# A change to a kernel

A Trainium2 kernel in raw Bass. Each change is traced through the code before it is run; then its result is given, and at the end why.

## The kernel

This version passes the check below. Parts that the changes do not touch are left out, as marked.

~~~python
from contextlib import ExitStack
import math
import concourse.bass as bass
from concourse import mybir
F32 = mybir.dt.float32
BF16 = mybir.dt.bfloat16
I16 = mybir.dt.int16
I32 = mybir.dt.int32
U32 = mybir.dt.uint32
ALU = mybir.AluOpType
ACT = mybir.ActivationFunctionType
X = mybir.AxisListType.X
P = 128
TILES = 14
EARLY = 10
ACT_TILES = 4
# ... lines 17 to 24 left out
RING = 4
# ... lines 26 to 32 left out
GROUP = 512
# ... lines 34 to 43 left out
class At:
    def __init__(self, k, mul, off):
        self.k, self.mul, self.off = k, mul, off
    def number(self, lead=0):
        return self.k * self.mul + (self.off + lead)
    def slot(self, lead=0, ring=None):
        return (self.off + lead) % (ring or self.mul)
    def landed(self, dmas, lead=0, ring=None):
        ring = ring or self.mul
        return self.k * (16 * dmas * (self.mul // ring)) + 16 * dmas * ((self.off + lead) // ring + 1)
class Ticks:
    def __init__(self, sem, names, back):
        self.sem, self.names, self.back, self.at = sem, names.split(), back, 0
# ... lines 57 to 61 left out
    def value(self, name, at, lead=0):
        n = len(self.names)
        return at.k * (n * at.mul) + ((at.off + lead + self.back) * n + self.names.index(name) + 1)
    def wait(self, eng, name, at, lead=0):
        eng.wait_ge(self.sem, self.value(name, at, lead))
# ... lines 67 to 74 left out
        self.at = self.names.index(ahead[0]) if ahead else 0
# ... lines 76 to 82 left out
        self.at = n if then else 0
def build(nc, x, src_t, dst, W, att_src, att_dst, g_bias, g_gamma, g_beta, Wr, br, W1, b1, W2, b2,
          f_gamma, f_beta, out, N, E):
    D = x.shape[1]
    H, C = att_src.shape
    NE, _, F = W1.shape
    KD, KF = D // P, F // P
    chunks, STEPS, BLOCKS, GROUPS = sizes(N, E)
# ... lines 91 to 93 left out
    TW = AD + H
# ... lines 95 to 104 left out
    QB = GROUP // P
# ... lines 106 to 114 left out
    with ExitStack() as ctx:
        def sb(name, shape, dt=F32):
            return ctx.enter_context(nc.sbuf_tensor(name, shape, dt))
        def sem(name):
            return ctx.enter_context(nc.semaphore(name))
        bank = [ctx.enter_context(nc.psum_tensor(f"bank{i}", [P, 512], F32)) for i in range(8)]
# ... lines 121 to 129 left out
        ones = sb("ones", [P, P])
# ... lines 131 to 209 left out
        wr_sb = sb("wr_sb", [P, KD, NE])
        rt = sb("rt", [1, 16, NE])
        top_i = sb("top_i", [1, NE], U32)
        top_ii = sb("top_ii", [1, NE], I32)
        wtop = sb("wtop", [P, 2])
        b1_sb = sb("b1_sb", [P, 2, KF])
        b2_sb = sb("b2_sb", [P, 2, D])
        b2_w = sb("b2_w", [P, D])
        fst = sb("fst", [P, QB, 6])
        fmv = sb("fmv", [P, QB, 2])
        ft = sb("ft", [P, QB])
        fv = sb("fv", [P, QB])
        fh = sb("fh", [P, QB])
        fq = sb("fq", [P, QB])
        flat_msg = msg[:, :, :, :].rearrange("p a t c -> p (a t c)")
        flat_rows = rows[:, :, :, :].rearrange("p a t c -> p (a t c)")
        flat_oh = oh[:, :, :, :].rearrange("p a t n -> p (a t n)")
        def part(flat, at, *shape):
            names = "abcd"[:len(shape)]
            assert at + math.prod(shape) <= flat.shape[1]
            return flat[:, at:at + math.prod(shape)].rearrange(
                f"p ({' '.join(names)}) -> p {' '.join(names)}", **dict(zip(names, shape)))
        n_in, n_row, n_xT = PAIR_RING * 2 * D, PAIR_RING * 2 * TW, 4 * KD * P
        x_in = part(flat_msg, 0, PAIR_RING, 2, D)
        row_out = part(flat_msg, n_in, PAIR_RING, 2, TW)
        xT = part(flat_msg, n_in + n_row, 2, 2, KD, P)
        w_att = part(flat_msg, n_in + n_row + n_xT, KD, 2, D)
        hT = part(flat_msg, 0, 2 * KF, GROUP)
        fxn = part(flat_msg, 2 * TILES * HC1 - 3 * QB * D, 3, QB, D)
        assert 2 * TILES * HC1 - 3 * QB * D >= max(TILES * HC1, 2 * KF * GROUP)
        slot_size, n_w = TILES * TW, 2 * KD * F
        EP = chunks * TILES
        wide = flat_rows[:, 0:EP].bitcast(I32)
        x_idx = flat_oh[:, 0:chunks * TILES].bitcast(I32)
        assert 2 * EP <= GATHERS * TW
        x_parts = [slice(i, min(i + X_BATCH, chunks)) for i in range(0, chunks, X_BATCH)]
        x_ring = X_SLOT * (RING - 1) // X_BATCH
        slot_parts = X_SLOT // X_BATCH
# ... lines 248 to 262 stand in the diff
        s_x = [sem(f"s_x{i}") for i in range(PAIR_RING)]
        s_tab = [sem(f"s_tab{i}") for i in range(PAIR_RING)]
        s_pad = sem("s_pad")
        s_sched = sem("s_sched")
        s_wide = sem("s_wide")
        s_narrow = sem("s_narrow")
# ... lines 269 to 272 left out
        s_win = [sem(f"s_win{i}") for i in range(RING)]
        s_xidx = sem("s_xidx")
        s_xrow = [sem(f"s_xrow{i}") for i in range(x_ring)]
        s_xsrc = [sem(f"s_xsrc{i}") for i in range(x_ring)]
        s_xrest = sem("s_xrest")
        s_xe = [sem(f"s_xe{i}") for i in range(2)]
# ... lines 279 to 285 stand in the diff
        s_stored = sem("s_stored")
        s_const = sem("s_const")
        s_pool = sem("s_pool")
        s_setup = sem("s_setup")
        s_once = sem("s_once")
        s_exp = sem("s_exp")
# ... lines 292 to 294 left out
        s_sp_held = sem("s_sp_held")
# ... lines 296 to 299 left out
        MSGS = [f"msg{i}" for i in range((TILES - ACT_TILES) // 2)]
        dve2 = Ticks(sem("dve2"), """
# ... lines 302 to 306 left out
        act2 = Ticks(sem("act2"), """oh_b* we we_act carry msgs0 ln2 y2 asrc^ msgs rexp acc carried nT oh* xrow xT wself selfm ln1 y1 xln xrstd""", 6)
        pe2 = Ticks(sem("pe2"), "nodemax* agg lT^ nT xrow xT lastT^ turned^ expand* carry half", 6)
        fin = At(0, 1, 0)
# ... lines 310 to 312 left out
        HID = [f"h{i}" for i in range(2 * KF)]
        def each(name, n=4):
            return " ".join(f"{name}_{i}" for i in range(n))
# ... lines 316 to 323 left out
        psX = [bank[i][:, :].rearrange("p (b k n) -> p b k n", b=2, k=KD) for i in (0, 1)]
        psH = [bank[i][:, 0:D + 2 * H] for i in (2, 3, 6, 7)]
        psW = bank[4][:, 0:D + 2 * H]
        psS = bank[5]
        psT, psR, psM = bank[0][0:SR, 0:P], bank[0][:, P:P + SR], bank[0][:, P + SR:P + 4 * SR]
        psO = [bank[i][:, :].bitcast(BF16)[:, 0:TILES // 2 * P] for i in (1, 2)]
        psE = bank[3][:, 0:3 * 2 * H * TILES]
        psA = bank[4][:, 0:HC1]
        psC = bank[5][0:1, 0:AW]
        psXT = [bank[5][:, 320:320 + P], bank[6][:, 328:328 + P]]
        psXR = bank[6][:, 64:64 + D + H]
        psV = bank[6][:, 0:TILES * H].rearrange("p (t h) -> p t h", h=H)
        psN = bank[7][:, 0:KD * (P + 1)].rearrange("p (k n) -> p k n", k=KD)
        psU = [bank[i][:, :] for i in range(PF)]
        psAl, psGa = [u[:, 0:HG] for u in psU], [u[:, HG:] for u in psU]
        psBe = [bank[i][:, :].rearrange("p (m n) -> p m n", m=2) for i in (4, 5)]
        psY = [bank[i][:, :].rearrange("p (q d) -> p q d", d=D) for i in (6, 7)]
        N_ATT = 3
        N_WX = N_ATT + 1
        N_LOWS = N_WX + 10
        N_DIAG = N_LOWS + 1 + 2 * 9 + 4
# ... lines 345 to 354 stand in the diff
        block = ctx.enter_context(nc.Block())
        def row(v):
            return v.rearrange("(a d) -> a d", a=1)
        def head_cols(ap):
            return ap.rearrange("p (h c) -> p h c", h=H)
        def over(ap, n):
            return ap.unsqueeze(len(ap.shape)).to_broadcast([*ap.shape, n])
        def hold(eng, counted, at=None):
            if at is None or not isinstance(at.k, int):
                eng.sem_inc(counted, 1)
        def four(k, step):
            for j in range(RING):
                step(At(k, RING, j + 1), -2, 5)
        def far_rounds(eng, total, step, long=False, left=0):
            end = left * RING + 3
            with eng.If(total > SURE * RING + 3):
                with eng.Fori(SURE - left, (STEPS - 3) // RING - left, WALK) as far:
                    with eng.If(far * RING + end < total):
                        with nc.Fori(far, far + WALK, engines=[eng.engine], hint_back_edge=long) as k:
# ... lines 374 to 376 left out
        def walk(eng, total, step, long=False, **final):
            early = eng.value_load(tot_i[0:1, 1:2], min_val=(SURE - 1) * RING + 3, max_val=STEPS - RING)
            for j in range(-4, 1):
                step(At(0, RING, j), -j, 5)
            for n in range(1, (SURE - 1) * RING + 1):
                step(At(0, RING, n), -2, 5)
            far_rounds(eng, total, step, long, left=1)
            for j in range(RING):
                step(At(early // RING, RING, j + 1), -2, 5, **(final if j == RING - 1 else {}))
        def among(lo, hi):
            return [lo <= lag <= hi for lag in (-2, -1, 0, 1, 2, 3, 4, 5)]
        def behind(total):
            return [At(total // RING, RING, j) for j in (1, 2, 3)]
        def each_pair(begin, end):
            return [At(p // PAIR_RING, PAIR_RING, p % PAIR_RING) for p in range(begin, end)]
        def pair_ahead(c):
            return (c - X_AHEAD) * PAIRS // chunks
        def stage(c):
            c = (c + x_turn * X_BATCH) % (x_ring * X_BATCH)
            return (c // X_SLOT + 1) * slot_size + c % X_SLOT * D
        def parts_of(slot):
            return [len(x_parts) - x_ring + (slot - 1) * slot_parts + j for j in range(slot_parts)]
        def x_rows_out(part):
            return (x_src.rearrange("(q i) d -> q (i d)", i=chunks)[:, part.start * D:part.stop * D],
                    flat_rows[:, bass.ds(stage(part.start), (part.stop - part.start) * D)])
# ... lines 402 to 411 left out
        def steps_to_run(eng):
            eng.wait_ge(s_setup, N_SETUP)
            return eng.value_load(tot_i[0:1, 0:1], min_val=SURE * RING + 3, max_val=STEPS)
        @block.sync
        def _(sp):
            sp.dma_start(wx[:, :, 0:D], W.rearrange("(k p) n -> p k n", p=P)).then_inc(s_w, 16)
            def load_pair(at, lead):
                sp.dma_start(x_in[:, at.slot(lead), :, :],
                             x[bass.ds(at.number(lead) * PAIR, PAIR), :].rearrange("(p b) d -> p b d", b=2))\
                  .then_inc(s_x[at.slot(lead)], 16)
            for b in range(3):
                load_pair(At(0, PAIR_RING, 0), b)
            sp.wait_ge(s_setup, 1)
# ... lines 425 to 427 left out
            for i, v in enumerate((g_bias, g_gamma, g_beta)):
                sp.dma_start(g_aff[:, i, :], row(v).to_broadcast([P, D])).then_inc(s_aff, 16)
            sp.dma_start(wr_sb[:, :, :], Wr.rearrange("(k p) e -> p k e", p=P)).then_inc(s_fwr, 16)
            sp.dma_start(rt[:, 0, :], row(br)).then_inc(s_fwr, 16)
            def store_pair(at, lead):
                p1_act.wait(sp, "lg1", at, lead)
                hold(sp, s_sp_held, at)
                sp.dma_start(table[bass.ds(at.number(lead) * PAIR, PAIR), :].rearrange("(p b) c -> p b c", b=2),
                             row_out[:, at.slot(lead), :, :]).then_inc(s_tab[at.slot(lead)], 16)
            def store_x(i):
                landed = sum(p.stop - p.start for p in x_parts[i % x_ring:i + 1:x_ring])
                sp.wait_ge(s_xrow[i % x_ring], 16 * landed)
                hold(sp, s_sp_held)
                sp.dma_start(*x_rows_out(x_parts[i])).then_inc(s_xsrc[i % x_ring], 16)
            def pair(at, more, stores=True):
                if more:
                    p1_pe.wait(sp, "T*", at, -2)
                    hold(sp, s_sp_held, at)
                    p1_dve.wait(sp, "stats*", at, -2)
                    hold(sp, s_sp_held, at)
# ... lines 448 to 464 left out
            def load_edges(at):
                slot = at.slot(1)
                c = entry(1, at, 5, chunks - 1)
                sp.dma_start(idx[slot][:, :], src_t[bass.ds(c * P, P), :]).then_inc(s_idx[slot], 16)
            def load_dst(slot, c):
                sp.dma_start(dst_s[:, slot, :], dst16.rearrange("(t o e) -> t o e", o=1, e=P)
                             [bass.ds(c * TILES, TILES), :, :].to_broadcast([TILES, R5, P])).then_inc(s_dst[slot], 16)
                sp.dma_start(dst_b[:, slot, :], dst16.rearrange("(a e) -> a e", e=CHUNK)
                             [bass.ds(c, 1), :].to_broadcast([P, CHUNK])).then_inc(s_dst[slot], 16)
            def load_window(at, lead):
                slot = at.slot(lead)
                w = entry(0, at, lead, N)
                sp.dma_start(tab_w[:, slot, :], table[bass.ds(w, P), :]).then_inc(s_win[slot], 16)
                sp.dma_start(x_w[:, slot, :], x[bass.ds(w, P), :]).then_inc(s_win[slot], 16)
            def store_xn(at, slot):
                w = entry(0, at, 0, N)
                sp.dma_start(xn_rows[bass.ds(w, P), :], xn[:, slot, :]).then_inc(s_xn, 16)
                sp.dma_start(xn_cols[:, :, bass.ds(w, P)].rearrange("k p n -> p k n"), xn_t[:, slot, :, :])\
                  .then_inc(s_xn, 16)
            def load_x(slot, c):
                sp.dma_start(xe[:, slot, :], x_src[bass.ds(c * P, P), :]).then_inc(s_xe[slot], 16)
            def step(at, lo, hi):
                before, prev, own, ahead, far, to_row, to_turn, to_load = among(lo, hi)
                if to_load:
                    dve2.wait(sp, "xstat", at, -1)
                    hold(sp, s_sp_held, at)
                    pe2.wait(sp, "xT", at, -1)
                    hold(sp, s_sp_held, at)
                    load_x(at.slot(5, 2), entry(1, at, 5, chunks - 1))
                if ahead:
                    sp.wait_ge(s_rows[at.slot(1)], rows_landed(at, 1))
                    hold(sp, s_sp_held, at)
                    load_edges(at)
                if far:
                    dve2.wait(sp, "ohT^", at)
                    hold(sp, s_sp_held, at)
                    load_dst(at.slot(0, 2), entry(1, at, 4, chunks - 1))
                if prev:
                    sp.wait_ge(s_mid, at.k * (16 * RING) + 16 * (at.off + 1))
                    hold(sp, s_sp_held, at)
                if prev:
                    dve2.wait(sp, "xmid", at)
                    hold(sp, s_sp_held, at)
                    w = entry(0, at, -1, N)
                    sp.dma_start(x_mid[bass.ds(w, P), :], x_o[:, at.slot(-1, 2), 0:D]).then_inc(s_mid, 16)
                    if ahead:
                        load_window(at, 3)
                if before:
                    sp.wait_ge(s_xn, at.k * (32 * RING) + 32 * (at.off + 1))
                    hold(sp, s_sp_held, at)
                    dve2.wait(sp, "xn", at)
                    hold(sp, s_sp_held, at)
                    act2.wait(sp, "nT", at)
                    hold(sp, s_sp_held, at)
                    store_xn(At(at.k, at.mul, at.off - 2), at.slot(0, 2))
# ... lines 520 to 527 left out
            hold(sp, s_sp_held)
# ... lines 529 to 531 left out
            for j in range(RING):
                pairs(IDX_AT[j], IDX_AT[j + 1])
                c = sp.value_load(step_tab[0:1, 1, TAB_LEAD + j:TAB_LEAD + j + 1], min_val=0, max_val=chunks - 1)
                sp.dma_start(idx[j][:, :], src_t[bass.ds(c * P, P), :]).then_inc(s_idx[j], 16)
# ... lines 536 to 539 left out
            for i, p in enumerate(x_parts):
# ... lines 541 to 543 left out
            hold(sp, s_sp_held)
            for j in range(2):
                load_dst(j, sp.value_load(step_tab[0:1, 1, TAB_LEAD + j:TAB_LEAD + j + 1], min_val=0, max_val=chunks - 1))
            x_left(sp, range(len(x_parts) - x_ring, len(x_parts)))
            load_x(0, sp.value_load(step_tab[0:1, 1, TAB_LEAD:TAB_LEAD + 1], min_val=0, max_val=chunks - 1))
# ... lines 549 to 551 left out
            def loop_step(at, lo, hi):
                step(at, lo, hi)
                if lo >= 1:
                    load_window(At(0, RING, 0), RING - lo)
                if lo == 1:
                    for i, v in enumerate((f_gamma, f_beta)):
# ... lines 558 to 561 left out
                    for r, n in col_pads:
                        sp.dma_start(xn_cols[:, :, r:r + n].rearrange("k p n -> p k n"),
                                     zeros[:, 0:n].unsqueeze(1).to_broadcast([P, KD, n])).then_inc(s_pad, 16)
                if lo == 0:
                    sp.wait_ge(s_pad, 16 * (2 * len(pads) + len(col_pads)))
                    hold(sp, s_sp_held, at)
            walk(sp, total, loop_step)
            ahead_of_last, last, over_last = behind(total)
            step(ahead_of_last, -2, 0)
            def load_rows(at, lead, to, rows_of):
                sp.dma_start(to[:, at.slot(lead), :, :],
                             rows_of[bass.ds(at.number(lead) * GROUP, GROUP), :].rearrange("(q p) d -> p q d", p=P))\
                  .then_inc(s_fx[at.slot(lead)], 16)
            def load_cols(at, lead):
                sp.dma_start(fxT[:, at.slot(lead), :, :],
                             xn_cols[:, :, bass.ds(at.number(lead) * GROUP, GROUP)].rearrange("k p n -> p k n"))\
# ... lines 578 to 580 left out
                load_rows(at, lead, fxn, xn_rows)
                load_rows(at, lead, fx, x_mid)
            dve2.wait(sp, MSGS[-1], last, -2)
            hold(sp, s_sp_held)
            act2.wait(sp, "msgs", last, -2)
            hold(sp, s_sp_held)
# ... lines 587 to 592 stand in the diff
                load_cols(At(0, 3, 0), g)
                load_rows(At(0, 3, 0), g, fxn, xn_rows)
            step(over_last, -2, -1)
            fin_act.wait(sp, "nT", fin)
            hold(sp, s_sp_held)
            sp.wait_ge(s_xn, (total + 2) * 32)
            hold(sp, s_sp_held)
            store_xn(last, 0)
            for slot in range(RING):
                for sem_, n in ((s_idx, (total + (RING - 1 + RING - 1 - slot)) // RING * 16),
                                (s_win, (total + (1 + RING - 1 - slot)) // RING * 32)):
                    sp.wait_ge(sem_[slot], n)
                    hold(sp, s_sp_held)
            for slot in range(2):
                sp.wait_ge(s_dst[slot], (total + (1 + 2 - slot)) // 2 * 32)
                hold(sp, s_sp_held)
                sp.wait_ge(s_xe[slot], (total + (RING - slot)) // 2 * 16)
                hold(sp, s_sp_held)
# ... lines 611 to 620 stand in the diff
                sp.dma_start(w2_sb[:, i, :, :],
                             W2[bass.ds(e, 1), :, :].rearrange("o (k p) f -> p (o k) f", p=P)).then_inc(s_fw2, 16)
                sp.dma_start(b2_sb[:, i, :], b2[bass.ds(e, 1), :].to_broadcast([P, D])).then_inc(s_fw2, 16)
            sp.wait_ge(s_mid, (total + 2) * 16)
            hold(sp, s_sp_held)
            sp.wait_ge(s_xn, (total + 3) * 32)
            hold(sp, s_sp_held)
            sp3.credit(sp)
            with sp.Fori(0, (GROUPS - 1) // 6) as k:
                for j in range(6):
                    at3, at2 = At(k * 2, 3, j), At(k * 3, 2, j)
                    dve3.wait(sp, "out", at2, -1)
                    hold(sp, s_sp_held)
                    load_group(at3, 2)
                    dve3.wait(sp, "out", at2)
                    hold(sp, s_sp_held)
                    sp.dma_start(out[bass.ds(at2.number() * GROUP, GROUP), :].rearrange("(q p) d -> p q d", p=P),
                                 fo[:, at2.slot(), :, :]).then_inc(s_stored, 16)
                    sp.wait_ge(s_stored, at2.k * 32 + 16 * (j + 1))
                    hold(sp, s_sp_held)
                    sp3.skip(sp, ["stored"], at2)
            last = At(0, 2, GROUPS - 1)
            dve3.wait(sp, "out", last)
            hold(sp, s_sp_held)
            tail = [(r, min(P, N - r)) for r in range((GROUPS - 1) * GROUP, N, P)]
            for q, (r, n) in enumerate(tail):
                sp.dma_start(out[r:r + n, :], fo[0:n, last.slot(), q, :]).then_inc(s_stored, 16)
            sp.wait_ge(s_stored, 16 * (GROUPS - 1 + len(tail)))
            for j in range(3):
                sp.wait_ge(s_fx[j], 48 * len([g for g in range(GROUPS + 1) if g % 3 == j]))
        @block.gpsimd
        def _(pool):
            pool.iota(iota_col[:, :], [[0, 1]], base=0, channel_multiplier=1,
                      allow_small_or_imprecise_dtypes=True).then_inc(s_const, 1)
            pool.memset(ones[:, :], 1.0).then_inc(s_const, 1)
# ... lines 656 to 662 left out
            def gather_x(c):
# ... lines 664 to 669 left out
                pool.indirect_dma_start(flat_rows[:, bass.ds(stage(c), D)], None, x,
                                        bass.IndirectOffsetOnAxis(ap=x_idx[:, c * TILES + GATHERS:(c + 1) * TILES], axis=0),
# ... lines 672 to 682 left out
            def gather(at, lo, hi, repeated=False, cell=0, tiles=GATHERS):
# ... lines 684 to 691 left out
                if not first_row:
                    act2.wait(pool, "msgs", at, -3)
                    hold(pool, s_granted, at)
                    dve2.wait(pool, MSGS[-1], at, -3)
# ... lines 696 to 703 left out
                for t in range(GATHERS):
# ... lines 705 to 709 left out
                    if t < tiles:
                        n = LAST_ROWS if tiles < GATHERS and t == tiles - 1 else P
                        pool.indirect_dma_start(rows[0:n, slot, t, :], None, table,
                                                bass.IndirectOffsetOnAxis(ap=idx[slot][0:n, t:t + 1], axis=0),
                                                bounds_check=None, oob_is_err=False).then_inc(s_rows[slot], 16)
            for n in range(-4, SURE * RING + 1):
                gather(At(0, RING, n), -n if n < 1 else -2, 5)
# ... lines 717 to 720 left out
            pool.wait_ge(s_once, 4)
            for g in range(GROUPS - 1):
                at, at3 = At(0, 2, g), At(0, 3, g)
                b11, b21 = [fxT[:, at3.slot(), k, 0:HG] for k in range(KD)]
                b12, b22 = [fxT[:, at3.slot(), k, HG:] for k in range(KD)]
                pool.wait_ge(s_fx[at3.slot()], at3.landed(3))
# ... lines 727 to 734 left out
        def _(pe):
# ... lines 736 to 750 left out
            pe.wait_ge(s_setup, N_ATT)
            for k in range(KD):
                mm = pe.matmul(psW[:, D:], ones[:, :], wx[:, k, D:], start=(k == 0), stop=(k == KD - 1))
            mm.then_inc(s_once, 1)
            pe.wait_ge(s_setup, N_WX)
# ... lines 756 to 771 left out
            pe.wait_ge(s_setup, N_LOWS)
            pe.matmul(psS[:, 0:256], ones[0:1, :], lows[0:1, 1, :], start=True, stop=True)
            pe.matmul(psS[:, 256:512], ones[0:1, :], lows[0:1, 2, :], start=True, stop=True).then_inc(s_once, 1)
            pairs(SCHED_AT[0], SCHED_AT[1])
            pe.wait_ge(s_setup, N_DIAG)
# ... lines 777 to 780 left out
            mm.then_inc(s_once, 1)
# ... lines 782 to 789 left out
            def step(at, lo, hi, late=True, before_carry=0):
                s, q = at.slot(0, 2), at.slot(-1, 2)
                before, prev, own, ahead, far, to_row, to_turn, to_load = among(lo, hi)
                def sums(tiles, of, lead):
                    for t in tiles:
                        if t == TILES - ACT_TILES:
                            act2.wait(pe, "msgs0", at, lead)
                        elif t == TILES - ACT_TILES // 2:
                            act2.wait(pe, "msgs", at, lead)
                        elif t % 2 == 0 and t // 2 < len(MSGS):
                            dve2.wait(pe, MSGS[t // 2], at, lead)
                        mm = pe.matmul(psA, oh[:, of, t, :], msg[:, of, t, :], start=(t == 0), stop=(t == TILES - 1))
                    return mm
                if ahead:
                    dve2.wait(pe, "LAST_LO*", at)
# ... lines 805 to 824 left out
                if before:
                    dve2.wait(pe, "xn", at)
                    dve2.wait(pe, "zsum", at, -1)
# ... lines 828 to 833 left out
                if to_row:
                    dve2.wait(pe, MSGS[-1], at)
# ... lines 836 to 841 left out
                if to_turn:
                    pe.wait_ge(s_xe[at.slot(4, 2)], at.landed(1, 4, 2))
                    dve2.wait(pe, MSGS[-1], at)
# ... lines 845 to 851 left out
                if far:
                    dve2.wait(pe, "LASTMAX^", at)
                    pe2.mark("lastT^", pe.matmul(psR, lastmax[:, :], ident[0:SR, 0:SR], start=True, stop=True))
                    dve2.wait(pe, "ohT^", at)
# ... lines 856 to 862 left out
                if ahead:
                    dve2.wait(pe, "LO*", at)
# ... lines 865 to 873 left out
                if prev:
                    dve2.wait(pe, "merged3", at)
# ... lines 876 to 880 left out
                if own:
                    act2.wait(pe, "acc", at)
                    pe2.mark("half", sums(range(before_carry, EARLY), s, 0))
                else:
                    pe2.skip(pe, ["half"], at)
            walk(pe, total, step)
            ahead_of_last, last, over_last = behind(total)
            step(ahead_of_last, -2, 1)
# ... lines 889 to 895 stand in the diff
                    return w1_sb[:, e, k, (2 * h + i) * P:(2 * h + i + 1) * P]
                def combo(c, m):
                    e, h = divmod(m, KF // 2)
# ... lines 899 to 905 stand in the diff
                    if m % 2:
                        pe3.mark(f"P2_{m // 2}", mm)
                pool3.wait(pe, "T4", at)
                pe.wait_ge(s_setup, N_COMBOS)
                for m in range(PF):
                    act3.wait(pe, f"p1_{m}", at)
                    pe3.mark(f"P5_{m}", pe.matmul(psGa[m], combo(0, m), fx_c[:, 0, :], start=False, stop=True,
                                                  skip_group_check=True))
                for m in range(PF):
                    act3.wait(pe, f"p5_{m}", at)
                    pe3.mark(f"P6_{m}", pe.matmul(psAl[m], combo(1, m), fx_c[:, 1, :], start=False, stop=True,
                                                  skip_group_check=True))
                for m in range(PF):
# ... lines 919 to 924 stand in the diff
                                                  skip_group_check=True))
                for m in range(PF):
                    act3.wait(pe, f"c21_{m}", at)
                    pe3.mark(f"P3_{m}", pe.matmul(psGa[m], combo(3, m), x1[1], start=False, stop=True,
                                                  skip_group_check=True))
                dve3.wait(pe, "res", at, -1)
                pe.wait_ge(s_setup, N_EXPERT)
                for q in range(QB):
                    for f in range(2 * KF):
                        e, fk = divmod(f, KF)
                        if q == QB // 2 and f % 2 == 0:
                            act3.wait(pe, f"c12_{f // 2}", at)
                        mm = pe.matmul(psY[q // 2][:, q % 2, :], hT[:, f, q * P:(q + 1) * P], w2_sb[:, e, fk, :],
                                       start=(f == 0), stop=(f == 2 * KF - 1))
                pe3.mark("out", mm)
            def last_group(at, at3):
                n = QL * P
                pe.wait_ge(s_fx[at3.slot()], at3.landed(3))
                for f in range(2 * KF):
                    e, fk = divmod(f, KF)
# ... lines 945 to 947 left out
                    for k in range(KD):
                        mm = pe.matmul(psU[f % len(psU)][:, 0:n], w1_sb[:, e, k, fk * P:(fk + 1) * P],
                                       fxT[:, at3.slot(), k, 0:n], start=(k == 0), stop=(k == KD - 1))
                    fin_pe3.mark(HID[f], mm)
                dve3.wait(pe, "res", at, -1)
                for q in range(QL):
                    for f in range(2 * KF):
                        e, fk = divmod(f, KF)
                        if q == 0:
                            fin_act3.wait(pe, HID[f], fin)
                        mm = pe.matmul(psY[q // 2][:, q % 2, :], hT[:, f, q * P:(q + 1) * P], w2_sb[:, e, fk, :],
                                       start=(f == 0), stop=(f == 2 * KF - 1))
                fin_pe3.mark("out", mm)
            fin_dve.wait(pe, "xn", fin)
            dve2.wait(pe, "zsum", over_last)
            for k in range(KD):
                mm = pe.matmul(psN[:, k, :], xn[:, 0, k * P:(k + 1) * P], turn_by[:, 2, :], start=True, stop=True)
            mm.then_inc(s_once, 1)
            pe.wait_ge(s_setup, N_MEAN)
            pe.wait_ge(s_fwr, 64)
# ... lines 968 to 977 stand in the diff
        @block.scalar
        def _(act):
            x_lists = src_t[0:chunks * P, :].rearrange("(q i) t -> q (i t)", i=chunks)
            act.dma_start(x_idx[:, 0:X_FIRST * TILES], x_lists[:, 0:X_FIRST * TILES]).then_inc(s_xidx, 16)
            for i, v in enumerate((att_src, att_dst)):
# ... lines 983 to 1010 left out
            pair_rstd(At(0, PAIR_RING, 0), 0)
# ... lines 1012 to 1017 left out
            def step(at, lo, hi, late=True, missing=0):
                s, q = at.slot(0, 2), at.slot(-1, 2)
                before, prev, own, ahead, far, to_row, to_turn, to_load = among(lo, hi)
                def copy_one_hots(to):
                    half = TILES // 2
                    for i in range(2):
                        ins = act.activation(to[:, i * half:(i + 1) * half, :],
# ... lines 1025 to 1040 left out
                if own:
                    dve2.wait(act, "DMIN", at)
# ... lines 1043 to 1056 left out
                if before:
                    dve2.wait(act, "mv_m", at)
# ... lines 1059 to 1075 left out
                if prev:
                    dve2.wait(act, "r_d", at)
                    act2.mark("rexp", act.activation(r_f[:, :], r_d[:, :], ACT.Exp))
                    pe2.wait(act, "agg", at)
                    dve2.wait(act, "biased3", at, -1)
# ... lines 1081 to 1116 left out
                if own:
                    dve2.wait(act, "self_d", at)
# ... lines 1119 to 1127 left out
                if prev:
                    dve2.wait(act, "mv", at)
# ... lines 1130 to 1134 left out
                if to_turn:
                    dve2.wait(act, "xvar", at)
# ... lines 1137 to 1142 left out
            ahead_of_last, last, over_last = behind(total)
# ... lines 1144 to 1150 left out
            act.wait_ge(s_setup, N_MEAN)
# ... lines 1152 to 1154 left out
            for n in N_EXP:
                act.wait_ge(s_setup, n)
                act.activation(rt[:, 13, :], rt[:, 14, :], ACT.Exp).then_inc(s_exp, 1)
            act3.credit(act)
            def group(at):
                def bias(i, m):
                    e, h = divmod(m, KF // 2)
                    return b1_sb[:, e, 2 * h + i:2 * h + i + 1]
                for m in range(PF):
                    pe3.wait(act, f"P1_{m}", at)
                    act3.mark(f"p1_{m}", act.activation(hT[:, 2 * m, 0:HG], psAl[m], ACT.Copy))
                for m in range(PF):
                    pe3.wait(act, f"P5_{m}", at)
                    act3.mark(f"p5_{m}", act.activation(hT[:, 2 * m + 1, HG:], psGa[m], ACT.Copy))
                for m in range(PF):
                    pe3.wait(act, f"P6_{m}", at)
                    act3.mark(f"u2_{m}", act.activation(hT[:, 2 * m, HG:], psAl[m], ACT.Copy))
                for m in range(PF):
                    if m % 2 == 0:
                        dve4.wait(act, f"c11_{m // 2}", at)
                    act3.mark(f"c11_{m}", act.activation(hT[:, 2 * m, 0:HG], hT[:, 2 * m, 0:HG], ACT.Gelu, bias=bias(0, m)))
                for m in range(PF):
                    pe3.wait(act, f"P4_{m}", at)
                    act3.mark(f"c21_{m}", act.activation(hT[:, 2 * m + 1, 0:HG], psAl[m], ACT.Gelu, bias=bias(1, m)))
                for m in range(PF):
                    dve4.wait(act, f"c22_{m}", at)
                    act3.mark(f"c22_{m}", act.activation(hT[:, 2 * m + 1, HG:], hT[:, 2 * m + 1, HG:], ACT.Gelu, bias=bias(1, m)))
                for m in range(PF):
                    dve4.wait(act, f"c12_{m}", at)
                    act3.mark(f"c12_{m}", act.activation(hT[:, 2 * m, HG:], hT[:, 2 * m, HG:], ACT.Gelu, bias=bias(0, m)))
# ... lines 1185 to 1196 left out
        def _(dve):
            done = [0]
            def link(ins):
                done[0] += 1
                ins.then_inc(s_setup, 1)
                dve.wait_ge(s_setup, done[0])
# ... lines 1203 to 1238 left out
            dve.wait_ge(s_once, 1)
# ... lines 1240 to 1266 left out
            dve.wait_ge(s_once, 2)
# ... lines 1268 to 1300 left out
            dve.wait_ge(s_once, 3)
# ... lines 1302 to 1313 left out
            def step(at, lo, hi):
# ... lines 1315 to 1322 left out
                def done(name):
                    if name not in left_out:
                        dve2.wait(dve, name, at)
# ... lines 1326 to 1362 left out
                pr, part = psR.rearrange("p (t r) -> p t r", r=R5), [last_p[:, :, i, :] for i in range(3)]
# ... lines 1364 to 1382 left out
                mark(own, "D", lambda: dve.tensor_tensor(le[:, :, :], ze[:, :, :], edge_v[:, :, H:], ALU.subtract))
# ... lines 1384 to 1530 left out
            ahead_of_last, last, over_last = behind(total)
# ... lines 1532 to 1560 left out
            def halves(at):
# ... lines 1562 to 1566 left out
                for m in range(PF):
                    pe3.wait(dve, f"P7_{m}", at)
                    dve4.mark(f"c22_{m}", dve.tensor_tensor(hT[:, 2 * m + 1, HG:], psAl[m], hT[:, 2 * m + 1, HG:], ALU.add))
                for m in range(PF):
                    pe3.wait(dve, f"P3_{m}", at)
                    dve4.mark(f"c12_{m}", dve.tensor_tensor(hT[:, 2 * m, HG:], psGa[m], hT[:, 2 * m, HG:], ALU.add))
            def summed(at, at3, n_q, out):
                y = fo[:, at.slot(), 0:n_q, :]
                out()
                sp3.wait(dve, "stored", at, -2)
                for i in range(0, n_q, 2):
                    n = min(2, n_q - i)
                    ins = dve.tensor_tensor(y[:, i:i + n, :], psY[i // 2][:, 0:n, :], fxn[:, at3.slot(), i:i + n, :], ALU.add)
                dve3.mark("res", ins)
            def finished(at, at3, n_q):
                y = fo[:, at.slot(), 0:n_q, :]
# ... lines 1583 to 1585 left out
                dve3.mark("b2", dve.tensor_tensor(y, y, b2_w[:, :].unsqueeze(1).to_broadcast([P, n_q, D]), ALU.add))
# ... lines 1587 to 1589 left out
                for q in range(n_q):
                    ins = dve.scalar_tensor_tensor(out=y[:, q, :], in0=y[:, q, :], scalar=fmv[:, q, 0:1],
                                                   in1=f_aff[:, 0, :], op0=ALU.subtract, op1=ALU.mult)
# ... lines 1593 to 1599 left out
                dve3.mark("out", dve.tensor_tensor(y, y, fx[:, at3.slot(), 0:n_q, :], ALU.add))
# ... lines 1601 to 1603 left out
            dve2.wait(dve, "xmid", over_last)
# ... lines 1605 to 1611 left out
            fin_dve.mark("xn", dve.tensor_scalar(xn[:, 0, :], x_o[:, 0, 0:D], x_o[:, 0, D:D + 1], ln2[:, 3:4],
                                                 ALU.subtract, ALU.mult))
            dve.wait_ge(s_once, 4)
            link(dve.tensor_tensor(zcol[:, :], zcol[:, :], psN[:, :, P], ALU.add))
            assert done[0] == N_MEAN
            dve.wait_ge(s_once, 5)
            link(dve.scalar_tensor_tensor(out=rt[:, 1, :], in0=bank[4][0:1, 0:NE], scalar=1.0 / N, in1=rt[:, 0, :],
                                          op0=ALU.mult, op1=ALU.add))
            exps = [0]
            def softmax(src, to):
                link(dve.tensor_reduce(rt[:, 15, 0:1], rt[:, src, :], X, ALU.max))
                link(dve.tensor_scalar(rt[:, 14, :], rt[:, src, :], rt[:, 15, 0:1], None, ALU.subtract))
                assert done[0] == N_EXP[exps[0]]
                exps[0] += 1
                dve.wait_ge(s_exp, exps[0])
                link(dve.tensor_reduce(rt[:, 15, 1:2], rt[:, 13, :], X, ALU.add))
                link(dve.reciprocal(rt[:, 15, 2:3], rt[:, 15, 1:2]))
                link(dve.tensor_scalar(rt[:, to, :], rt[:, 13, :], rt[:, 15, 2:3], None, ALU.mult))
            softmax(1, 2)
            capacity = float(math.ceil(N * CAPACITY_FACTOR / NE))
            link(dve.tensor_scalar(rt[:, 3, :], rt[:, 2, :], float(N), 1e-30, ALU.mult, ALU.max))
            link(dve.reciprocal(rt[:, 4, :], rt[:, 3, :]))
            link(dve.tensor_scalar(rt[:, 5, :], rt[:, 4, :], capacity, 1.0, ALU.mult, ALU.min))
            link(dve.tensor_tensor(rt[:, 6, :], rt[:, 5, :], rt[:, 2, :], ALU.mult))
            link(dve.max(rt[:, 8, :], rt[:, 6, :]))
# ... lines 1637 to 1642 stand in the diff
            assert done[0] == N_EXP[exps[0]]
            dve.wait_ge(s_exp, exps[0] + 1)
            link(dve.tensor_reduce(rt[:, 15, 1:2], rt[:, 13, 0:2], X, ALU.add))
            link(dve.reciprocal(rt[:, 15, 2:3], rt[:, 15, 1:2]))
# ... lines 1647 to 1663 stand in the diff
                link(dve.tensor_scalar(flat, flat, wtop[:, i:i + 1], None, ALU.mult))
            link(dve.tensor_scalar(b2_w[:, :], b2_sb[:, 0, :], wtop[:, 0:1], None, ALU.mult))
            link(dve.scalar_tensor_tensor(out=b2_w[:, :], in0=b2_sb[:, 1, :], scalar=wtop[:, 1:2], in1=b2_w[:, :],
                                          op0=ALU.mult, op1=ALU.add))
            assert done[0] == N_EXPERT
            def groups(g, n_q=QB):
                return At(0, 2, g), At(0, 3, g), n_q
            for g in range(GROUPS - 1):
                at = At(0, 2, g)
# ... lines 1673 to 1677 left out
            whole, short = groups(GROUPS - 2), groups(GROUPS - 1, QL)
# ... lines 1679 to 1682 left out
def kernel(**inputs):
# ... lines 1684 to 1686 left out
    N, E = inputs["x"].shape[0], inputs["src"].shape[0]
    chunks, _, blocks, _ = sizes(N, E)
# ... lines 1689 to 1711 left out
~~~

## The check

Each version is built for the chip and then run in the instruction-level simulator with its race detector on. The run must end, and the outputs must be finite and agree with the reference within bounds. A version can fail by a data race, a semaphore race, a deadlock, NaN or inf, wrong values, a read of memory that it has not written, or a refusal by the build. The simulator fills memory that was never written with NaN and refuses most reads of bytes that still belong to an earlier tile. The race detector takes semaphore waits and drains, with what follows from them, as order. Queue order serves between TensorE's matmuls and transposes, except in the row-tile case below; on another engine it does not order a compute instruction's write after an earlier compute instruction's read, whatever the distance. It also counts as data races, when nothing orders them, two engines on one PSUM bank and 32-partition quadrant, reads included; two matmuls from different row tiles of one tiling mode into one bank and quadrant; and two Pool instructions in which different Q7 cores both read or both write the same 16 partitions, the cores being counted from each operand's start partition. A wait on an engine's compute instruction covers its earlier compute instructions. Most reads of SBUF or PSUM bytes last written under another tensor's name are refused, padding included.

## Change 1, to the kernel above

~~~diff
--- before.py
+++ after.py
@@ -248,15 +248,17 @@
         x_turn = -len(x_parts) % x_ring
         narrow = flat_rows[:, EP:2 * EP].bitcast(I16)[:, 0:EP]
         fx = part(flat_rows, 0, 3, QB, D)
-        w1_sb = part(flat_rows, slot_size, 2, KD, F)
-        w2_sb = part(flat_rows, slot_size + n_w, 2, KF, D)
-        fo = part(flat_rows, slot_size + 2 * n_w, 2, QB, D)
-        fxT = part(flat_rows, 3 * slot_size, 3, KD, GROUP)
+        n_all = NE * KD * F
+        w1_all = part(flat_rows, 3 * QB * D, NE, KD, F)
+        fxT = part(flat_rows, RING * slot_size - 3 * KD * GROUP, 3, KD, GROUP)
+        w1_sb = sb("w1_sb", [P, 2, KD, F])
+        w2_sb = sb("w2_sb", [P, 2, KF, D])
+        fo = sb("fo", [P, 2, QB, D])
         HG, PF = GROUP // 2, KF
         assert KD == 2 and KF % 2 == 0 and PF == 4
         w1_c = part(flat_oh, 0, 4, 2, KF // 2, P)
         fx_c = part(flat_oh, 4 * KF * P, 4, HG)
-        assert 3 * QB * D <= slot_size and slot_size + 2 * n_w + 2 * QB * D <= 3 * slot_size
+        assert 3 * QB * D + n_all <= RING * slot_size - 3 * KD * GROUP
         s_w = sem("s_w")
         s_att = sem("s_att")
         s_aff = sem("s_aff")
@@ -279,7 +281,7 @@
         s_mid = sem("s_mid")
         s_xn = sem("s_xn")
         s_fwr = sem("s_fwr")
-        s_fw1 = [[sem(f"s_fw1_{i}_{half}") for half in range(2)] for i in range(2)]
+        s_fw1 = sem("s_fw1")
         s_fb1 = sem("s_fb1")
         s_fw2 = sem("s_fw2")
         s_fx = [sem(f"s_fx{i}") for i in range(3)]
@@ -345,10 +347,11 @@
         N_SETUP = N_DIAG + 2
         N_MEAN = N_SETUP + 2 + 1
         N_PICKED = N_MEAN + 13
-        N_EXP = [N_MEAN + 3, N_PICKED + 2, N_PICKED + 7]
+        N_CHOSEN = [N_PICKED + 1, N_PICKED + 2]
+        N_COMBOS = N_PICKED + 6
+        N_EXP = [N_MEAN + 3, N_COMBOS + 2, N_COMBOS + 7]
         N_TOP = N_EXP[2] + 3
-        N_COMBOS = N_TOP + 5
-        N_EXPERT = N_COMBOS + 4
+        N_EXPERT = N_TOP + 5
         WTOP = 9
         pads = [(r, min(P, XO_ROWS - r)) for r in range(N, XO_ROWS, P)]
         col_pads = [(r, min(D, XO_ROWS - r)) for r in range(N, XO_ROWS, D)]
@@ -587,6 +590,12 @@
             for g in range(2):
                 load_rows(At(0, 3, 0), g, fx, x_mid)
             step(last, -2, 0)
+            dve2.wait(sp, MSGS[-1], last)
+            hold(sp, s_sp_held)
+            act2.wait(sp, "msgs", last)
+            hold(sp, s_sp_held)
+            sp.dma_start(w1_all.rearrange("p e k f -> p (e k) f"),
+                         W1.rearrange("e (k p) f -> p (e k) f", p=P)).then_inc(s_fw1, 16)
             pe2.wait(sp, "agg", last)
             hold(sp, s_sp_held)
             for g in range(2):
@@ -611,10 +620,6 @@
             sp.wait_ge(s_setup, N_PICKED)
             picked = [sp.value_load(top_ii[0:1, i:i + 1], min_val=0, max_val=NE - 1) for i in range(2)]
             for i, e in enumerate(picked):
-                for half in range(2):
-                    f = slice(half * F // 2, (half + 1) * F // 2)
-                    sp.dma_start(w1_sb[:, i, :, f], W1[bass.ds(e, 1), :, f].rearrange("o (k p) f -> p (o k) f", p=P))\
-                      .then_inc(s_fw1[i][half], 16)
                 sp.dma_start(b1_sb[:, i, :], b1[bass.ds(e, 1), :].rearrange("o (k p) -> p (o k)", p=P),
                              allow_slow_non_contiguous=True).then_inc(s_fb1, 16)
             for i, e in enumerate(picked):
@@ -889,7 +894,7 @@
             step(last, -2, 0, before_carry=EARLY // 2)
             step(over_last, -2, -1, late=LAST_LATE)
             pe3.credit(pe)
-            def group(at, at3):
+            def group(at, at3, between=None):
                 x0, x1 = [fxT[:, at3.slot(), k, 0:HG] for k in range(KD)], [fxT[:, at3.slot(), k, HG:] for k in range(KD)]
                 def block_of(i, k, m):
                     e, h = divmod(m, KF // 2)
@@ -899,7 +904,7 @@
                     return w1_c[:, c, e, h, :]
                 pe.wait_ge(s_fx[at3.slot()], at3.landed(3))
                 for m in range(PF):
-                    pe.wait_ge(s_fw1[m // 2][m % 2], 16)
+                    pe.wait_ge(s_setup, N_CHOSEN[m // (PF // 2)])
                     pe3.mark(f"P1_{m}", pe.matmul(psAl[m], block_of(0, 0, m), x0[0], start=True, stop=True))
                 for m in range(PF):
                     mm = pe.matmul(psBe[m // 2][:, m % 2, :], block_of(0, 1, m), x0[1], start=True, stop=True)
@@ -919,6 +924,8 @@
                     act3.wait(pe, f"u2_{m}", at)
                     pe3.mark(f"P7_{m}", pe.matmul(psAl[m], combo(2, m), fx_c[:, 2, :], start=False, stop=True,
                                                   skip_group_check=True))
+                if between:
+                    between()
                 for m in range(PF):
                     dve4.wait(pe, f"c22_{m}", at)
                     pe3.mark(f"P4_{m}", pe.matmul(psAl[m], block_of(1, 1, m), fx_c[:, 3, :], start=False, stop=True,
@@ -968,10 +975,12 @@
             for k in range(KD):
                 mm = pe.matmul(bank[4][0:1, 0:NE], zcol[:, k:k + 1], wr_sb[:, k, :], start=(k == 0), stop=(k == KD - 1))
             mm.then_inc(s_once, 1)
-            pe.wait_ge(s_setup, N_TOP)
-            pe.matmul(bank[5][:, 0:2], ones[0:1, :], rt[0:1, WTOP, 0:2], start=True, stop=True).then_inc(s_once, 1)
-            pe.wait_ge(s_setup, N_TOP + 1)
-            with pe.Fori(0, (GROUPS - 1) // 6) as k:
+            def weights_out():
+                pe.wait_ge(s_setup, N_TOP)
+                pe.matmul(psY[1][:, 0, 0:2], ones[0:1, :], rt[0:1, WTOP, 0:2], start=True, stop=True).then_inc(s_once, 1)
+            for j in range(6):
+                group(At(0, 2, j), At(0, 3, j), weights_out if j == 0 else None)
+            with pe.Fori(1, (GROUPS - 1) // 6) as k:
                 for j in range(6):
                     group(At(k * 3, 2, j), At(k * 2, 3, j))
             last_group(At(0, 2, GROUPS - 1), At(0, 3, GROUPS - 1))
@@ -1637,6 +1646,18 @@
             link(dve.max_index(top_i[:, :], rt[:, 8, :], rt[:, 6, :]))
             link(dve.tensor_copy(top_ii[:, :], top_i[:, :]))
             assert done[0] == N_PICKED
+            picked = [dve.value_load(top_ii[0:1, i:i + 1], min_val=0, max_val=NE - 1) for i in range(2)]
+            dve.wait_ge(s_fw1, 16)
+            for i, e in enumerate(picked):
+                link(dve.tensor_copy(w1_sb[:, i, :, :].unsqueeze(1), w1_all[:, bass.ds(e, 1), :, :]))
+                assert done[0] == N_CHOSEN[i]
+            a11, a12, a21, a22 = [w1_sb[:, :, k, :].rearrange("p e (h i f) -> p e h i f", i=2, f=P)[:, :, :, i, :]
+                                  for i in range(2) for k in range(KD)]
+            link(dve.tensor_tensor(w1_c[:, 0, :, :, :], a21, a22, ALU.add))
+            link(dve.tensor_tensor(w1_c[:, 1, :, :, :], w1_c[:, 0, :, :, :], a11, ALU.subtract))
+            link(dve.tensor_tensor(w1_c[:, 2, :, :, :], a11, a21, ALU.subtract))
+            link(dve.tensor_tensor(w1_c[:, 3, :, :, :], a12, w1_c[:, 1, :, :, :], ALU.subtract))
+            assert done[0] == N_COMBOS
             softmax(6, 7)
             link(dve.max(rt[:, 8, :], rt[:, 7, :]))
             link(dve.tensor_scalar(rt[:, 14, :], rt[:, 8, :], rt[:, 8, 0:1], None, ALU.subtract))
@@ -1647,17 +1668,7 @@
             link(dve.tensor_scalar(rt[:, WTOP, 0:2], rt[:, 13, 0:2], rt[:, 15, 2:3], None, ALU.mult))
             assert done[0] == N_TOP
             dve.wait_ge(s_once, 6)
-            link(dve.tensor_copy(wtop[:, :], bank[5][:, 0:2]))
-            for e in range(2):
-                for half in range(2):
-                    dve.wait_ge(s_fw1[e][half], 16)
-            a11, a12, a21, a22 = [w1_sb[:, :, k, :].rearrange("p e (h i f) -> p e h i f", i=2, f=P)[:, :, :, i, :]
-                                  for i in range(2) for k in range(KD)]
-            link(dve.tensor_tensor(w1_c[:, 0, :, :, :], a21, a22, ALU.add))
-            link(dve.tensor_tensor(w1_c[:, 1, :, :, :], w1_c[:, 0, :, :, :], a11, ALU.subtract))
-            link(dve.tensor_tensor(w1_c[:, 2, :, :, :], a11, a21, ALU.subtract))
-            link(dve.tensor_tensor(w1_c[:, 3, :, :, :], a12, w1_c[:, 1, :, :, :], ALU.subtract))
-            assert done[0] == N_COMBOS
+            link(dve.tensor_copy(wtop[:, :], psY[1][:, 0, 0:2]))
             dve.wait_ge(s_fw2, 64)
             for i in range(2):
                 flat = w2_sb[:, i, :, :].rearrange("p k d -> p (k d)")
~~~

### Trace

1. Hunks in order.
   - Views: `w1_all` is new in `flat_rows` from column `3 * QB * D`. `fxT` moves to the end of `flat_rows`. `w1_sb`, `w2_sb` and `fo` become tensors of their own.
   - `s_fw1` becomes one semaphore.
   - The `s_setup` constants gain `N_CHOSEN`, and `N_COMBOS`, `N_EXP` and `N_EXPERT` move.
   - SP loads all of `W1` after `step(last, ...)`. The per-expert `W1` loads go.
   - PE: `group` takes `between`, P1 waits on `N_CHOSEN`, the `wtop` broadcast moves to bank 7 in the middle of group 0, six groups are unrolled, and the `Fori` starts at 1.
   - DVE copies the chosen experts by `value_load`, and the combos move before `softmax(6, 7)`.

2. Sizes. `KD == 2`, so D is 256; `PF == 4`, so F is 512. `QB` is 4. `fx` takes 3*4*256 = 3072 columns and `fxT` takes 3*2*512 = 3072. `n_all` is NE*1024. The assertion requires 3072 + NE*1024 <= RING*slot_size - 3072, which is exactly that `w1_all` ends before `fxT` begins. The values of `TW` and NE are not printed; with about 264 and 8 it reads 11264 <= 11712. The three views are therefore disjoint if the build accepts the assertion. `fxT` ends at RING*slot_size, and `part` asserts that bound.

3. New SBUF: `w1_sb` 2*2*512*4 = 8192 bytes, `w2_sb` 2*4*256*4 = 8192, `fo` 2*4*256*4 = 8192, together 24 KiB per partition. Most allocations are left out, so the total cannot be formed. This stays a residual risk for the build, with nothing printed against it.

4. Does the `W1` load overwrite rows that are still read? It covers the part of slot 0 beyond `fx`, slots 1 and 2, and perhaps the head of slot 3. SP issues it after `dve2.wait(sp, MSGS[-1], last)` and `act2.wait(sp, "msgs", last)`. `last` is the final step that runs with `own`, since `over_last` runs with bounds -2 to -1. The messages are the last consumers of `rows`, split between DVE and ACT, and both ends are waited. The gathers were waited for, by ACT or through it, before those consumers read. The staging of x in slots 1 to 3 ended before the steps used them. Whether the left-out end of the gather code issues one more gather is not printed; the wait before it, `act2.wait(pool, "msgs", at, -3)`, ties a gather to a slot the messages have left. The printed lines close this for the messages' reads, not for such a further gather.

5. Can SP block there for ever? Its next printed wait is `pe2.wait(sp, "agg", last)`. No DMA sits between the new waits and the old one that the messages need. Each has a `hold` behind it, as the SP waits around them have.

6. The DMA shape. `W1.rearrange("e (k p) f -> p (e k) f", p=P)`: k steps P*F and e steps KD*P*F, so (e k) is one uniform step. The destination is [P, NE*KD, F], contiguous. Runs are 2 KiB, at most a few thousand descriptors over 16 engines. One DMA raises `s_fw1` by 16, and `dve.wait_ge(s_fw1, 16)` asks for the full count, which the Trainium skill on DMA completion gives as the only value that means all data landed.

7. `s_setup` by hand from `N_PICKED` = p. Two copies give p+1 and p+2, equal to `N_CHOSEN`. Four combos give p+6 = `N_COMBOS`. `softmax(6, 7)` links twice to p+8 = `N_EXP[1]`, then three times to p+11; `max` and the subtraction give p+13 = `N_EXP[2]`. Reduce, reciprocal and scale give p+16 = `N_TOP`. Then the `wtop` copy, two scalings of `w2_sb` and two `b2_w` instructions give N_TOP+5 = `N_EXPERT`. Every assertion holds.

8. The dynamic copy. `top_ii` is linked, so DVE has waited for it before `dve.value_load`. `w1_sb[:, i, :, :].unsqueeze(1)` is [P,1,2,512], and so is the `bass.ds(e, 1)` slice. Both are F32 in SBUF, starting at partition 0. The bytes were written under the name `rows` and are read through it, while `w1_sb` is written under its own name before PE reads it.

9. P1 on PE. `block_of(0, 0, m)` has e = m // 2, and `N_CHOSEN[m // (PF // 2)]` is the same index: m = 0, 1 wait p+1, m = 2, 3 wait p+2. P2 comes after P1_3 on PE, so both copies are covered. `combo` is guarded by `N_COMBOS`, whose combos are written into `flat_oh` after DVE met `s_once` 5; that follows all of PE's aggregation matmuls, the last readers of `oh` there. ACT's earlier writes there are behind `s_exp` 1, which DVE waited for in the first softmax.

10. Does early P1 or P2 clash in PSUM? Banks 0 to 3 and 4, 5 are written from p+1 onward. Bank 4 held the logits, read by the link after `s_once` 5, before p+1. ACT's uses precede its first exp, and DVE waited for that. Bank 5 no longer holds the `wtop` result, which would have been lost to `psBe`; that result is now in `psY[1]`, bank 7.

11. Bank 7. Its earlier content `psN` is read by ACT before its exps and by DVE in the `zcol` link at `N_MEAN`; PE is past `N_TOP`. DVE reads it after `s_once` 6 in `wtop`. PE next writes bank 7 at q = 2 of group 0, after `pe.wait_ge(s_setup, N_EXPERT)`, which follows that copy. The first matmul there has `start=(f == 0)`, so stale bits do not matter. P4 and P3 in between use banks 0 to 3.

12. Is there a cycle through `weights_out`? PE reaches it after P7, needing ACT's p1, p5 and u2. ACT starts its groups after the third exp, needing `N_EXP[2]` at p+13, which DVE reaches without PE once `s_once` is 5: between that and `s_once` 6 it waits only for `s_fw1`, `s_exp` and its own links. PE's P1 needs only p+2, P5 needs p+6. T4 comes from Pool, which waits for `s_once` 4 and `s_fx`; its left-out lines are not guessed at. ACT's c11 waits for DVE, but after u2, and P1 to P7 need no c11. DVE then gets 6, finishes `N_EXPERT` and enters `halves`. PE waits at P4 for c22, given by `halves`. No cycle closes. The order of increments on `s_once` is unchanged, 5 before 6 on PE.

13. The unrolled trips. `At(0, 2, j)` for j 0 to 5 gives numbers 0 to 5, with the same `value` as `At(k*3, 2, j)` at k = 0; `At(0, 3, j)` gives the same `landed`. At k = 1 the loop continues at 3*2 + 0 = 6. Middle and last trips are untouched. With GROUPS - 1 equal to 6 the loop's range would be empty; GROUPS is not printed.

14. Removed waits. PE's `s_fw1` waits are replaced by `N_CHOSEN`; DVE's per-half waits by the single 16. PE's `N_TOP + 1` wait protected bank 5 and is covered by step 11. SP's storing of `fo` still follows `out`; `fo` is no longer in `rows`, so it has no alias. Lines 945-947 in `last_group` are not shown.

15. Weighing. No printed line leaves an access unordered or a count wrong. The riskiest new access is the `W1` load over the ring slots, closed by the waits on `MSGS[-1]` and `msgs` at `last`; next is the bank 7 result, closed by the `N_EXPERT` wait. The remaining risk is SBUF space and left-out lines. The forecast is that the version will pass.

Verdict before the run: it passes the check (chance of passing: 80 in 100).

### Result

The version passed the check.

## Why change 1 passed

A near version deadlocked:

~~~text
DeadlockException: Deadlock detected!
simulate(): machine quiescent with 47 timeline(s) still parked — deadlock:
  core 0 I-16354: parked on SemWait { wait: SyncWait { sync_type: semaphore, id: 188, ant_name: Some("pe3"), wait_mode: sem_ge_imm, wait_value: Some(76), wait_reg: None }, receive_overhead_ns: 35 }
  core 0 I-29346: parked on SemWait { wait: SyncWait { sync_type: semaphore, id: 189, ant_name: Some("dve4"), wait_mode: sem_ge_imm, wait_value: Some(23), wait_reg: None }, receive_overhead_ns: 29 }
[cut]
~~~

From that version to this one:

~~~diff
--- before.py
+++ after.py
@@ -925,4 +925,6 @@
                     pe3.mark(f"P7_{m}", pe.matmul(psAl[m], combo(2, m), fx_c[:, 2, :], start=False, stop=True,
                                                   skip_group_check=True))
+                if between:
+                    between()
                 for m in range(PF):
                     dve4.wait(pe, f"c22_{m}", at)
@@ -933,6 +935,4 @@
                     pe3.mark(f"P3_{m}", pe.matmul(psGa[m], combo(3, m), x1[1], start=False, stop=True,
                                                   skip_group_check=True))
-                if between:
-                    between()
                 dve3.wait(pe, "res", at, -1)
                 pe.wait_ge(s_setup, N_EXPERT)
~~~

The riskiest point is where PE sends the expert weights to `wtop`. `weights_out` raises `s_once` to 6, and DVE stops at `dve.wait_ge(s_once, 6)` before it links `N_EXPERT` and enters the group loop that runs `halves`. `halves` is what marks `c22_{m}`, for which PE waits before P4.

In the passing version `between()` stands after the P7 loop and before `dve4.wait(pe, f"c22_{m}", at)`. Up to there PE needs from ACT only `p1`, `p5` and `u2`, and from DVE only counts up to `N_TOP`, all linked before the `s_once` wait. So PE raises 6, DVE goes on, and c22 follows.

The near version called `between()` after the P3 loop. PE then met the c22 wait of group 0 first, DVE waited for the sixth increment, and that increment stood behind PE's wait: a cycle. Its run ended "machine quiescent with 47 timeline(s) still parked". The park on `dve4` for 23 is likely PE's c22 wait; the message names no engine, and which instruction parks on `pe3` for 76 is not settled by it. DVE's `s_once` wait is not in the uncut part. The deadlock comes from the message, the cycle from the code: each engine's stream meets its waits in program order.

On a chip. No chip run of this version is shown, and a pass in the simulator leaves that open.

The trace in hindsight. The forecast was right. Step 12 decided it: it followed `weights_out` after P7, saw that P1 to P7 need nothing from DVE beyond the counts linked before `s_once` 6, and put c22 after that. This is the cycle the near version ran into. Recounted, step 7 holds: p+2, p+6, p+8, p+13, p+16, then five more for `N_EXPERT`. One clause of step 10 is reversed: P2 writes `psBe` in banks 4 and 5 before `weights_out` runs, so a broadcast left in bank 5 would have overwritten P2's result there, rather than been lost to it; the step's conclusion stands. 

The pass settles step 3's doubt about space, step 2's assumed `TW` and NE as far as the assertion goes, and, for the simulator, the left-out Pool and gather lines in steps 4 and 12. The actual values of `TW`, NE and GROUPS stay unprinted.

To carry over. When a producer's instruction is moved into another engine's pipelined group, list every wait that engine meets before it, and check that none needs work which the consumer does only after receiving that instruction's result.
